# A change to a kernel

A Trainium2 kernel in raw Bass. Each change is traced through the code before it is run; then its result is given, and at the end why.

## The inputs

From the reference program:

~~~python
kernel_name = 'mk_vit_tower_d1_tok_img1024_r4_202159'
~~~

The reference program's inputs, by name, type and shape:

~~~text
x: float32 [64, 3, 96, 96]
L0_tok_ln1_g: float32 [768]
L0_tok_ln1_b: float32 [768]
L0_tok_W_proj: float32 [768, 256]
L0_tok_b_proj: float32 [256]
L0_tok_ln2_g: float32 [256]
L0_tok_ln2_b: float32 [256]
L0_tok_cls_token: float32 [1, 1, 256]
L0_tok_pos_emb: float32 [1, 37, 256]
L0_attn_Wq: float32 [256, 256]
L0_attn_bq: float32 [256]
L0_attn_Wk: float32 [256, 256]
L0_attn_bk: float32 [256]
L0_attn_Wv: float32 [256, 256]
L0_attn_bv: float32 [256]
L0_ffn_router_w: float32 [256, 8]
L0_ffn_router_b: float32 [8]
L0_ffn_w1: float32 [8, 256, 1024]
L0_ffn_b1: float32 [8, 1024]
L0_ffn_w2: float32 [8, 1024, 256]
L0_ffn_b2: float32 [8, 256]
L0_ffn_ln_g: float32 [256]
L0_ffn_ln_b: float32 [256]
~~~

## The kernel

This version passes the check below. Parts that the changes do not touch are left out, as marked.

~~~python
from contextlib import ExitStack
import concourse.bass as bass
from concourse import mybir
fp32 = mybir.dt.float32
fp32r = mybir.dt.float32r
bf16 = mybir.dt.bfloat16
i32 = mybir.dt.int32
u32 = mybir.dt.uint32
u16 = mybir.dt.uint16
ALU = mybir.AluOpType
ACT = mybir.ActivationFunctionType
AX = mybir.AxisListType
EPS = 1e-5
MASKED = -3.0e38
def rep(ap, dim, n):
    shape = list(ap.shape)
    shape[dim] = n
    return ap.broadcast_to(shape)
def vit_tower(nc, x, ln1_g, ln1_b, w_proj, b_proj, ln2_g, ln2_b, cls_token, pos_emb,
              wq_t, bq, wk_t, bk, wv_t, bv, router_w, router_b, w1, b1, w2, b2, ln_g, ln_b, out):
    IMAGES, PATCHES, PD = x.shape
    ED = w_proj.shape[1]
    L = PATCHES + 1
    PER = 128 // L
    P = 112
    TILES = -(-IMAGES // PER)
    LIVE_LAST = (IMAGES - PER * (TILES - 1)) * L
    PC = PD // 128
    EC = ED // 128
    E, _, HID = w1.shape
    HC = HID // 128
    CAP = int(IMAGES * L * 1.5 / E)
    JT = -(-CAP // P)
    SLOTS = JT * P
    COLS = E * JT
    EARLY = 16
    Q = 2 * TILES
    HALF = PD // 2
    WAYS = 16
    SHIFTS = [28, 24, 20, 16, 12, 8, 4, 0]
    XB_N = 4
    SKIP = 4096
    assert IMAGES * L + PER * L < SKIP
    assert Q + 2 < 64 and P <= 128
    KEYS = TILES * P
    ctx = ExitStack()
    with ctx:
        def sb(name, shape, dt=fp32):
            return ctx.enter_context(nc.sbuf_tensor(name, shape, dt))
        def sem(name):
            return ctx.enter_context(nc.semaphore(name))
        XW = 2 * ED + 1
        GC = 2 * ED
        x2_rows = nc.dram_tensor("x2_rows", [(Q + 2) * 128, XW], fp32, kind="Internal").ap()
        sums = nc.dram_tensor("sums", [1 + E * SLOTS, ED], fp32, kind="Internal").ap()
# ... lines 56 to 90 left out
        w2r = stage[:, EC * HID:2 * EC * HID].rearrange("p (k o) -> p k o", k=HC)
        rows = sb("rows", [P, max(3 * JT * ED, Q * (P + COLS) // 2)])
        sm, prev, fin = (rows[:, k * JT * ED:(k + 1) * JT * ED].rearrange("p (j f) -> p j f", j=JT) for k in range(3))
        ohlo = rows[:, 0:Q * P // 2].bitcast(bf16).rearrange("p (q c k) -> p q c k", c=P, k=2)
        ohhi = rows[:, Q * P // 2:Q * (P + COLS) // 2].bitcast(bf16).rearrange("p (q c k) -> p q c k", c=COLS, k=2)
        scratch128 = sb("scratch", [128, 14 * ED])
        scratch = scratch128[0:P, :]
        zero = sb("zero", [P, XW])
        keys = scratch128[:, 0:KEYS]
        wqs = scratch128[:, 0:EC * ED].rearrange("p (c e) -> p c e", c=EC)
        wks = scratch128[:, EC * ED:2 * EC * ED].rearrange("p (c e) -> p c e", c=EC)
        bqrep = scratch128[:, 2 * EC * ED:2 * EC * ED + EC * P].rearrange("p (c r) -> p c r", c=EC)
        vrepa = scratch[:, 0:EARLY * 128].rearrange("p (t m) -> p t m", m=128)
        vrepb = scratch[:, KEYS:KEYS + (TILES - EARLY) * 128].rearrange("p (t m) -> p t m", m=128)
        xstat = sb("xstat", [P, 2, 6])
        xmv = sb("xmv", [P, 2])
        zstat = sb("zstat", [P, 6])
        zmv = sb("zmv", [P, 2])
        z2 = sb("z2", [P, ED])
# ... lines 110 to 130 left out
        H = held[:, 0:TILES * ED].rearrange("p (t f) -> p t f", t=TILES)
        xg = held[:, :].rearrange("p (s j f) -> p s j f", s=XB_N, j=JT)
        LG = sb("LG", [P, E, TILES])
# ... lines 134 to 139 left out
        dl = sb("dl", [P, TILES])
        ed = sb("ed", [P, TILES])
# ... lines 142 to 144 left out
        V = sb("V", [P, E, TILES])
        V2 = sb("V2", [P, E, TILES])
        pidx = sb("pidx", [128, 1], i32)
        NR = len(SHIFTS)
        wayi = sb("wayi", [128, 1], i32)
        magic = sb("magic", [128, 1])
        wsh = sb("wsh", [128, NR], i32)
        step2 = sb("step2", [128, NR + 1], i32)
        cand = sb("cand", [128, NR + 1], i32)
        rest = sb("rest", [128, NR], i32)
        thr = cand[:, NR:NR + 1]
        cnt = sb("cnt", [128, 1])
        won = sb("won", [128, 1], bf16)
# ... lines 158 to 174 left out
        iorow = sb("iorow", [P, P])
        locen = sb("locen", [P, P])
# ... lines 177 to 186 left out
        lotab = sb("lotab", [P, P, 2], bf16)
        hitab = sb("hitab", [P, COLS, 2], bf16)
        gidx = sb("gidx", [P, COLS], u32)
        didx = sb("didx", [P, COLS], u32)
        WS = EC * HID
        HB = 4 * WS
        XB = HB + 4 * SLOTS
# ... lines 194 to 200 left out
        junk = wproj.rearrange("p c e -> p (c e)")[:, 0:KEYS // 2].bitcast(bf16)
# ... lines 202 to 211 left out
        pz = ctx.enter_context(nc.psum_tensor("pz", [128, 2, 512], fp32))
        pall = ctx.enter_context(nc.psum_tensor("pall", [128, 6, 512], fp32))
        def bank(b):
            return pz[:, b, :] if b < 2 else pall[:, b - 2, :]
        def over_ways(a, b, of=None):
            of = V if of is None else of
            return rep(of[:, :, a:b].rearrange("p e (t a) -> p t e a", a=1), 3, WAYS)
        def by_pair(a, n):
            return rep(a.rearrange("p (q a k) -> p q a k", a=1, k=2), 2, n)
        def each_pair(tab, n):
            return rep(tab.rearrange("p (a c) k -> p a c k", a=1), 1, n)
        c_w = sem("c_w"); c_g = sem("c_g"); c_a = sem("c_a"); c_l = sem("c_l")
        c_pool = sem("c_pool"); c_dve = sem("c_dve"); c_idx = sem("c_idx"); c_pe = sem("c_pe")
# ... lines 225 to 236 left out
        t_sb = sem("t_sb"); v_sb = sem("v_sb"); s_ps = sem("s_ps"); s_msk = sem("s_msk"); s_nm0 = sem("s_nm0")
        s_nmx = sem("s_nmx")
        p_ok = sem("p_ok"); pT_ps = sem("pT_ps"); pT_sb = sem("pT_sb"); o_ps = sem("o_ps")
        r_inv = sem("r_inv"); g_h = sem("g_h"); g_st = sem("g_st"); g_mv = sem("g_mv")
        g_rs0 = sem("g_rs0"); g_rs = sem("g_rs"); g_nb = sem("g_nb"); x2_ok = sem("x2_ok")
        x2_out = [sem("x2_out0"), sem("x2_out1")]
        x2T_ps = sem("x2T_ps"); x2T_sb = sem("x2T_sb"); l_ps = sem("l_ps"); l_sb = sem("l_sb")
        d_seq = sem("d_seq")
        r_dl = sem("r_dl"); r_ed = sem("r_ed"); r_V = sem("r_V"); r_VT = sem("r_VT"); r_key = sem("r_key"); r_rep = sem("r_rep")
        r_won = sem("r_won"); r_tab = sem("r_tab")
        r_n = sem("r_n"); r_pick = sem("r_pick"); r_thr = sem("r_thr"); r_ge = sem("r_ge"); r_pos = sem("r_pos")
        r_lo = sem("r_lo"); r_val = sem("r_val"); r_list = sem("r_list"); r_idx = sem("r_idx")
        w1_in = [sem("w1_in0"), sem("w1_in1")]; w2_in = [sem("w2_in0"), sem("w2_in1")]
        w1_hi = sem("w1_hi"); w1_lo = sem("w1_lo"); w2_hi = sem("w2_hi"); w2_lo = sem("w2_lo")
        g_col = sem("g_col"); y_k = sem("y_k"); yt_sb = sem("yt_sb")
        g_in = [[sem(f"g_in{a}_{b}") for b in range(JT)] for a in range(XB_N)]
        p_in = [sem(f"p_in{b}") for b in range(JT)]
        gT_ps = sem("gT_ps"); x_hi = sem("x_hi"); x_lo = sem("x_lo"); h_hi = sem("h_hi")
        h_lo = sem("h_lo"); u_ps = sem("u_ps"); u_sb = sem("u_sb")
# ... lines 256 to 262 left out
        def live(t):
            return not isinstance(t, int) or 0 <= t < TILES
        def need(eng, s, n):
            if not isinstance(n, int) or n > 0:
                eng.wait_ge(s, n)
        ROOTS = [[(0, JT)]] * (E - 1) + [[(a, a + 2) for a in range(0, JT, 2)]]
        def roots(e, j):
            return e + 1 + (j // 2 if e == E - 1 else 0)
        turn = {}
        def plain(eng, *waits):
            for w, n in waits:
                need(eng, w, n)
            if not isinstance(waits[0][1], int):
                if eng.engine not in turn:
                    turn[eng.engine] = sem(f"turn_{len(turn)}")
                eng.sem_inc(turn[eng.engine], 1)
        N_W, N_G, N_A, N_L = 16 * 4, 16 * 4 * PER, 16 * 8, 16 * 4
        SKEW = 6
        STEPS = TILES + SKEW
        def pipeline(eng, step, lo_, hi_, first=0):
            assert (hi_ - lo_) % 4 == 0
            for i in range(first, lo_):
                step(i, i % 4)
            with eng.Fori(0, (hi_ - lo_) // 4) as j:
                for k in range(4):
                    step(j * 4 + lo_ + k, (lo_ + k) % 4)
            for i in range(hi_, STEPS):
                step(i, i % 4)
        def at(t):
            return t if isinstance(t, int) else bass.ds(t, 1)
        def tile_of(buf, t):
            if isinstance(t, int):
                return buf[:, t, :]
            return buf[:, bass.ds(t, 1), :].rearrange("p a f -> p (a f)")
        def col(buf, t):
            return buf[:, t:t + 1] if isinstance(t, int) else buf[:, bass.ds(t, 1)]
        @block.sync
        def _(sp):
            def load_x(t, slot):
                n = min(PER, IMAGES - PER * t) if isinstance(t, int) else PER
                for m in range(PER):
                    if m < n:
                        src = x[PER * t + m] if isinstance(t, int) else \
                            x[bass.ds(t * PER + m, 1)].rearrange("a r f -> (a r) f")
                        sp.dma_start(xin[m * L + 1:(m + 1) * L, slot, :], src).then_inc(x_in[slot], 16)
# ... lines 308 to 310 left out
            def store_gates(a, b):
                for k in range(2):
                    sp.dma_start(gate_v[:, k, a:b], gate[:, k, a:b], allow_slow_non_contiguous=True).then_inc(g_col, 16)
# ... lines 314 to 316 left out
            def load(done, dst_, src):
                sp.dma_start(dst_, src).then_inc(done, 16)
# ... lines 319 to 335 left out
            def step(i, slot):
# ... lines 337 to 342 left out
                if live(t):
                    need(sp, x2_ok, t + 1)
                    dram = x2_v[:, 2 * t:2 * t + 2, :] if isinstance(t, int) else x2_v[:, bass.ds(t * 2, 2), :]
                    sp.dma_start(dram, rep(x2[:, par:par + 1, :], 1, 2)).then_inc(x2_out[par], 16)
                if isinstance(i, int) and i == 1:
                    load(c_l, lng[:, :], rep(ln_g, 0, P))
                    load(c_l, lnb[:, :], rep(ln_b, 0, P))
                    load(c_l, b1t[:, :], b1)
                    sp.dma_start(b2t[:, :], b2.rearrange("a (k p) -> p (a k)", p=128),
                                 allow_slow_non_contiguous=True).then_inc(c_l, 16)
                if isinstance(i, int) and i == 2:
                    sp.wait_ge(s_xz, 5)
# ... lines 355 to 357 left out
                    sp.dma_start(x2_rows.rearrange("(q p) f -> q p f", p=128)[:, P:128, :],
                                 rep(zero[0:Q + 2, 0:XW].rearrange("q (a f) -> q a f", a=1), 1, 128 - P)).then_inc(s_fill, 16)
                t = i - 6
                if live(t):
                    need(sp, hb, t + 1)
                    tile = H[:, t:t + 1, :] if isinstance(t, int) else H[:, bass.ds(t, 1), :]
                    dram = hb_v[:, 2 * t:2 * t + 2, :] if isinstance(t, int) else hb_v[:, bass.ds(t * 2, 2), :]
                    sp.dma_start(dram, rep(tile, 1, 2)).then_inc(h_out, 16)
                    n = LIVE_LAST if isinstance(t, int) and t == TILES - 1 else PER * L
                    dram = out[PER * L * t:PER * L * t + n, :] if isinstance(t, int) else out[bass.ds(t * (PER * L), n), :]
                    sp.dma_start(dram, tile[0:n, :, :].rearrange("p a f -> p (a f)")).then_inc(o_pre, 16)
            pipeline(sp, step, 9, 17)
            HALF_H, HALF_K = HID // 2, HC // 2
            def load_w1(e, h):
                cols = slice(h * HALF_H, (h + 1) * HALF_H)
                sp.dma_start(w1r[:, :, cols], w1[e].rearrange("(c p) h -> p c h", p=128)[:, :, cols])\
                    .then_inc(w1_in[h], 16)
            def load_w2(e, h):
                ks = slice(h * HALF_K, (h + 1) * HALF_K)
                sp.dma_start(w2r[:, ks, :], w2[e].rearrange("(k p) o -> p k o", p=128)[:, ks, :])\
                    .then_inc(w2_in[h], 16)
# ... lines 379 to 384 left out
            for a, b, n in ((0, EARLY, 1), (EARLY, TILES, 2)):
                sp.wait_ge(r_V, n)
                store_gates(a, b)
            sums_v = sums[1:1 + E * SLOTS, :].rearrange("(c p) f -> p c f", p=P)
            def store_sums(e):
                sp.wait_ge(y_sb, (e + 1) * JT)
                sp.dma_start(sums_v[:, e * JT:(e + 1) * JT, :], sm[:, :, :]).then_inc(s_out, 16)
# ... lines 392 to 409 left out
        def _(act):
            def load(done, dst_, src):
                nc.scalar.dma_start(dst_, src).then_inc(done, 16)
# ... lines 413 to 415 left out
            load(c_w, bproj[:, :], b_proj)
            act.wait_ge(c_pool, 1)
            nc.scalar.copy(ones2[:, :], onesrow[:, 0:P])
            def norm_x(t, slot):
                need(act, x_nb, t + 1)
                need(act, xT_ps, t)
                nc.scalar.activation(xn, xin[:, slot, :], ACT.Identity, bias=rs[:, 0, 2:3],
                                     scale=rs[:, 0, 1:2]).then_inc(x_n, 1)
            def high_x(t):
                need(act, xT_ps, t + 1)
                need(act, z_ps, t)
                nc.scalar.copy(xnTh.rearrange("p (b r) -> p b r", b=2), pz[:, :, 0:3 * P]).then_inc(xT_sb, 1)
            act.wait_ge(c_w, N_W)
            for c in range(PC):
# ... lines 430 to 434 left out
            def step(i, slot):
# ... lines 436 to 438 left out
                if live(t):
                    need(act, x2T_ps, t + 1)
                    need(act, l_ps, t)
                    nc.scalar.copy(x2T[:, :], bank(3)[:, 256:256 + EC * P]).then_inc(x2T_sb, 1)
                t = i + 1
                if live(t):
                    high_x(t)
                if isinstance(i, int) and i == 0:
                    act.wait_ge(c_wT, 2)
                    nc.scalar.copy(wqs[:, :, :], bank(3)[:, 0:EC * ED].rearrange("p (c e) -> p c e", c=EC)).then_inc(c_ws, 1)
                    nc.scalar.copy(wks[:, :, :], bank(4)[:, 0:EC * ED].rearrange("p (c e) -> p c e", c=EC)).then_inc(c_ws, 1)
                t = i - 3
                if live(t):
                    need(act, pT_ps, t + 1)
                    need(act, o_ps, t)
                    nc.scalar.copy(probT[:, :], bank(5)[0:P, 128:128 + P]).then_inc(pT_sb, 1)
                t = i - 2
                if live(t):
# ... lines 457 to 463 left out
                if live(t):
                    plain(act, (x1T_ps, t - 1), (h_nb, t + 1))
                    nc.scalar.activation(x1[:, odd, :], tile_of(H, t), ACT.Identity, bias=rs[:, 2, 2:3],
                                         scale=rs[:, 2, 1:2]).then_inc(x1_ok, 1)
                t = i - 5
                if live(t):
# ... lines 470 to 473 left out
                if live(t):
                    plain(act, (z_2, t + 1), (z_rs, t + 1))
                    nc.scalar.activation(tile_of(H, t), z2[:, :], ACT.Copy, scale=rs[:, 1, 1:2]).then_inc(z_sc, 1)
                if isinstance(i, int) and i == 1:
                    act.wait_ge(c_qk, 1)
                    nc.scalar.copy(wqk[:, :, :], bank(3)[:, 0:EC * ED].rearrange("p (c e) -> p c e", c=EC)).then_inc(c_tv, 1)
                    nc.scalar.copy(tb[:, :], bank(4)[:, 0:EC]).then_inc(c_tv, 1)
                    nc.scalar.copy(wv[:, :, ED], bank(4)[:, EC:2 * EC]).then_inc(c_tv, 1)
                    nc.scalar.copy(bvb[:, ED:ED + 1], bank(4)[0:P, 2 * EC:2 * EC + 1]).then_inc(c_tv, 1)
                t = i + 2
                if live(t):
                    norm_x(t, (slot + 2) % 4)
                t = i - 4
                if live(t):
                    plain(act, (x2T_ps, t - 1), (x2_out[par], 16 * (t // 2) if isinstance(t, int) else (t - par) * 8),
                          (g_nb, t + 1))
                    nc.scalar.activation(x2[:, par, :], tile_of(H, t), ACT.Identity, bias=rs[:, 3, 2:3],
                                         scale=rs[:, 3, 1:2]).then_inc(x2_ok, 1)
                t = i - 1
                if live(t):
                    need(act, x1T_ps, t + 1)
                    need(act, s_ps, t - 1)
                    nc.scalar.copy(x1T[:, odd, :], bank(6)[:, 0:EC * P]).then_inc(x1T_sb, 1)
                t = i - 2
                if live(t):
                    need(act, s_nmx, t + 1)
                    need(act, pT_ps, t)
                    need(act, g_h, t - 1)
                    nc.scalar.activation(prob[:, :], masked[:, :], ACT.Exp, bias=nmax[:, 0:1], scale=1.0 / ED,
                                         accum_out=psumr[:, par:par + 1]).then_inc(p_ok, 1)
                if isinstance(i, int) and i == TILES + 2:
                    act.wait_ge(r_dl, 1)
                    nc.scalar.activation(ed[:, 0:EARLY], dl[:, 0:EARLY], ACT.Exp).then_inc(r_ed, 1)
            pipeline(act, step, 6, 18)
            act.wait_ge(r_V, 1)
            nc.scalar.copy(vrepa.rearrange("p t (e w) -> p t e w", w=WAYS), over_ways(0, EARLY)).then_inc(r_rep, 1)
            act.wait_ge(r_dl, 2)
            nc.scalar.activation(ed[:, EARLY:TILES], dl[:, EARLY:TILES], ACT.Exp).then_inc(r_ed, 1)
            act.wait_ge(r_VT, 1)
            nc.scalar.copy(keys[:, 0:8 * P].rearrange("p (b r) -> p b r", b=2), pz[:, :, 0:4 * P]).then_inc(r_key, 1)
            nc.scalar.copy(keys[:, 8 * P:16 * P].rearrange("p (b r) -> p b r", b=2), pall[:, 0:2, 0:4 * P])\
                .then_inc(r_key, 1)
            act.wait_ge(r_VT, 2)
            nc.scalar.copy(keys[:, 16 * P:19 * P], pall[:, 2, 0:3 * P]).then_inc(r_key, 1)
            act.wait_ge(c_pool, 4)
            nc.scalar.copy(hitab[:, :, :], rep(iorow[:, 0:COLS].rearrange("p (c a) -> p c a", a=1), 2, 2)).then_inc(r_tab, 1)
            nc.scalar.copy(lotab[:, :, :], rep(locen[:, :].rearrange("p (c a) -> p c a", a=1), 2, 2)).then_inc(r_tab, 1)
            act.wait_ge(c_l, N_L)
            def w1_high(e, pr):
                act.wait_ge(w1_in[pr // 2], 16 * (e + 1))
                need(act, u_ps, (e - 1) * HC + 2 * pr + 2)
                cols = slice(pr * 256, (pr + 1) * 256)
                nc.scalar.copy(w1h[:, :, cols], w1r[:, :, cols]).then_inc(w1_hi, 1)
            def w2_high(e, pr):
                act.wait_ge(w2_in[pr // 2], 16 * (e + 1))
                need(act, y_k, (e - 1) * HC + 2 * pr + 2)
                ks = slice(2 * pr, 2 * pr + 2)
                nc.scalar.copy(w2h[:, ks, :], w2r[:, ks, :]).then_inc(w2_hi, 1)
            def x_high(e):
                act.wait_ge(gT_ps, e + 1)
                nc.scalar.copy(xgh[:, e % 2, :, :], pall[:, 4:6, 0:SLOTS]).then_inc(x_hi, 1)
            def gelu(e, k):
                u = e * HC + k
                act.wait_ge(u_ps, u + 1)
                need(act, h_lo, u - 1)
                nc.scalar.activation(hr[:, k % 2, :], bank(k % 2)[:, 0:SLOTS], ACT.Gelu,
                                     bias=col(b1t, u)).then_inc(u_sb, 1)
            def y_transposed(e):
                act.wait_ge(y_k, (e + 1) * HC)
                need(act, y_ps, 2 * e)
                for o in range(EC):
                    nc.scalar.activation(yT[:, o, :], pall[:, 2 * (e % 2) + o, 0:SLOTS], ACT.Identity,
                                         bias=col(b2t, e * EC + o)).then_inc(yt_sb, 1)
            def h_high(e, k):
                act.wait_ge(u_sb, e * HC + k + 1)
                nc.scalar.copy(hh[:, k % 2, :], hr[:, k % 2, :]).then_inc(h_hi, 1)
            for pr in range(2):
                w1_high(0, pr)
                w2_high(0, pr)
            nc.scalar.activation(warm[:, :], ed[:, 0:1], ACT.Gelu)
            x_high(0)
            for e in range(E):
                for k in range(HC):
                    gelu(e, k)
                    h_high(e, k)
                    if k == 0 and e > 0:
                        y_transposed(e - 1)
                    if k == 5 and e + 1 < E:
# ... lines 562 to 568 left out
        def _(pe):
            pe.wait_ge(c_pool, 1)
            pe.wait_ge(c_w, N_W)
            pe.wait_ge(c_dve, 1)
# ... lines 573 to 576 left out
            def turn_x(t):
                need(pe, x_n, t + 1)
                need(pe, xT_lo, t)
                for c in range(PC):
                    m = nc.tensor.transpose(bank(c // 3)[:, (c % 3) * P:(c % 3 + 1) * P],
                                            xn[:, c * 128:(c + 1) * 128], ident[0:P, 0:P])
                m.then_inc(xT_ps, 1)
# ... lines 584 to 693 left out
            pipeline(pe, step, 9, 21)
            pe.wait_ge(r_rep, 1)
            for t in range(EARLY):
                m = nc.tensor.transpose(bank(t // 4)[:, t % 4 * P:(t % 4 + 1) * P], vrepa[:, t, :], ident[0:P, 0:P])
            m.then_inc(r_VT, 1)
            for t in range(TILES - EARLY):
                if t % 3 == 0:
                    pe.wait_ge(r_rep, 2 + t // 3)
                m = nc.tensor.transpose(bank(4 + t // 3)[:, t % 3 * P:(t % 3 + 1) * P], vrepb[:, t, :], ident[0:P, 0:P])
                if t % 3 == 2:
                    m.then_inc(r_VT, 1)
            pe.wait_ge(r_key, 4)
            pe.wait_ge(c_pool, 4)
            for r in range(NR):
                pe.wait_ge(r_won, r + 1)
                nc.tensor.matmul(bank(r % 2)[:, 0:1], grp[:, :], won[:, :], start=True, stop=True).then_inc(r_n, 1)
            pe.wait_ge(r_pick, 1)
            nc.tensor.matmul(bank(2)[0:P, 0:E], onesf[:, 0:P], thrrow[:, :], start=True, stop=True).then_inc(r_thr, 1)
            pe.wait_ge(r_ge, 1)
            gev = ge[:, :, :, :].rearrange("p e s t -> p (e s t)")
            n = 2 * E * TILES
# ... lines 715 to 728 left out
            def gathered(e):
                need(pe, y_sb, (e - 1) * JT)
                need(pe, x_lo, e)
                for j in range(JT):
                    pe.wait_ge(g_in[e % XB_N][j], 16 * (e // XB_N + 1))
                    for c in range(EC):
                        m = nc.tensor.transpose(pall[:, 4 + c, j * P:(j + 1) * P],
                                                xg[:, e % XB_N, j, c * 128:(c + 1) * 128], ident[0:P, 0:P])
                m.then_inc(gT_ps, 1)
# ... lines 738 to 751 left out
            def project(e, k):
                if k == 0:
                    need(pe, yt_sb, EC * (e - 1))
                if k % 2 == 0:
                    pe.wait_ge(w2_lo, 4 * e + k // 2 + 1)
                pe.wait_ge(h_lo, e * HC + k + 1)
                for o in range(EC):
                    for n, (w, hs) in enumerate(((w2h, hh), (w2h, hl), (w2l, hh))):
                        m = nc.tensor.matmul(pall[:, 2 * (e % 2) + o, 0:SLOTS], w[:, k, o * 128:(o + 1) * 128],
                                             hs[:, k % 2, :], start=(k == 0 and n == 0),
                                             stop=(k == HC - 1 and n == 2))
                m.then_inc(y_k, 1)
            def by_slot(e):
                pe.wait_ge(yt_sb, EC * (e + 1))
                if e + 1 < E:
                    pe.wait_ge(x_lo, e + 2)
                for j in range(JT):
                    for o in range(EC):
                        at_ = (j % 2) * ED + o * 128
                        m = nc.tensor.transpose(pall[0:P, 4 + j // 2, at_:at_ + 128],
                                                yT[:, o, j * P:(j + 1) * P], ident[:, :])
                    if j % 2:
                        m.then_inc(y_ps, 1)
# ... lines 775 to 790 left out
        def _(dve):
            V_ = nc.vector
# ... lines 793 to 801 left out
            def link(inst):
                nonlocal seq
                seq += 1
                inst.then_inc(d_seq, 1)
                dve.wait_ge(d_seq, seq)
            def search_tables():
                V_.memset(magic[:, :], 2.0 ** 23)
                dve.wait_ge(c_idx, 1)
                link(V_.tensor_scalar(wayi[:, :], pidx[:, :], WAYS - 1, None, ALU.bitwise_and))
                link(V_.tensor_scalar(wsh[:, 0:1], wayi[:, :], 4, None, ALU.min))
                for r in range(1, NR):
                    V_.tensor_scalar(wsh[:, r:r + 1], wayi[:, :], SHIFTS[r], None, ALU.logical_shift_left)
                link(V_.tensor_scalar(cand[:, 0:1], wsh[:, 0:1], SHIFTS[0], None, ALU.logical_shift_left))
                for r in range(NR):
                    m = V_.scalar_tensor_tensor(step2[:, r + 1:r + 2], magic[:, :].bitcast(i32), SHIFTS[r],
                                                wsh[:, r:r + 1] if r else cand[:, 0:1],
                                                ALU.logical_shift_left, ALU.bitwise_xor)
                link(m)
                link(V_.tensor_tensor(step2[:, 1:NR], step2[:, 1:NR], wsh[:, 1:NR], ALU.bitwise_xor))
            search_tables()
            dve.wait_ge(c_w, N_W)
            dve.wait_ge(c_pool, 1)
            V_.tensor_copy(ln1bb[:, :, :], rep(ln1b[:, :].rearrange("p (c a) -> p c a", a=1), 2, 2)).then_inc(c_dve, 1)
            def stats_x(t, slot):
                need(dve, x_mv, t)
                if isinstance(t, int):
                    n = sum(min(PER, IMAGES - PER * s) for s in range(slot, t + 1, 4))
                    dve.wait_ge(x_in[slot], 16 * n)
                else:
                    dve.wait_ge(x_in[slot], (t - slot + 4) * (48 // 4))
                for hlf in range(2):
                    m = V_.bn_stats(xstat[:, hlf, :], xin[:, slot, hlf * HALF:(hlf + 1) * HALF])
                m.then_inc(x_st, 1)
            def aggr_x(t):
                plain(dve, (x_st, t + 1), (x_nb, t))
                V_.bn_aggr(xmv[:, :], xstat[:, :, :].rearrange("p a b -> p (a b)")).then_inc(x_mv, 1)
            def low_x(t):
                need(dve, xT_sb, t + 1)
                V_.tensor_tensor(xnTl.rearrange("p (b r) -> p b r", b=2), pz[:, :, 0:3 * P],
                                 xnTh.bitcast(fp32).rearrange("p (b r) -> p b r", b=2),
                                 ALU.subtract).then_inc(xT_lo, 1)
# ... lines 843 to 853 left out
            V_.tensor_tensor(zb[:, :], zb[:, :], zbh[:, :].bitcast(fp32), ALU.subtract).then_inc(c_zb, 1)
            V_.tensor_scalar(zbm[:, :], zbh[:, :].bitcast(fp32), ident[0:2, 0:1], None, ALU.mult).then_inc(c_zb, 1)
            dve.wait_ge(c_zb, 4)
            V_.scalar_tensor_tensor(zbias[:, :], zb[:, :], ident[0:2, 1:2], zbm[:, :], ALU.mult, ALU.add)\
# ... lines 858 to 862 left out
            def over_e(a):
                return a.rearrange("p e t -> p t e")
            def per_tile(a):
                return rep(a.rearrange("p (a t) -> p a t", a=1), 1, E)
            def best(a, b, k):
# ... lines 868 to 879 left out
                else:
                    V_.tensor_tensor(dl[:, a:b], m12[:, 1, a:b], m12[:, 0, a:b], ALU.subtract).then_inc(r_dl, 1)
            def gates(a, b, n):
                dve.wait_ge(r_ed, n)
                link(V_.tensor_scalar(dl[:, a:b], ed[:, a:b], 1.0, None, ALU.add))
                link(V_.reciprocal(gate[:, 0, a:b], dl[:, a:b]))
# ... lines 886 to 889 left out
                if a:
                    for h in range(2):
                        c, d = a + 3 * h, a + 3 * h + 3
                        V_.tensor_tensor(vrepb[:, 3 * h:3 * h + 3, :].rearrange("p t (e w) -> p t e w", w=WAYS),
                                         over_ways(c, d), over_ways(c, d, V2), ALU.add).then_inc(r_rep, 1)
                    dve.wait_ge(r_rep, 3)
                V_.tensor_tensor(V[:, :, a:b], V[:, :, a:b], V2[:, :, a:b], ALU.add).then_inc(r_V, 1)
            def step(i, slot):
                par = slot % 2
# ... lines 899 to 932 left out
                if live(t):
                    if isinstance(t, int) and t == 0:
                        dve.wait_ge(c_tv, 4)
                        dve.wait_ge(c_pool, 2)
                    need(dve, v_ps, t + 1)
                    need(dve, o_ps, t - 1)
# ... lines 939 to 975 left out
                if isinstance(i, int) and i == 5:
                    dve.wait_ge(c_pool, 4)
                    V_.tensor_copy(code[:, :].bitcast(u16), codef[:, :])
                if isinstance(i, int) and i in (TILES, TILES + 1):
                    dve.wait_ge(l_sb, EARLY)
                    best(0, EARLY, i - TILES)
                if isinstance(i, int) and i == TILES + 3:
                    gates(0, EARLY, 1)
            pipeline(dve, step, 6, 18)
            dve.wait_ge(l_sb, TILES)
            for k in range(2):
                best(EARLY, TILES, k)
            gates(EARLY, TILES, 2)
            BIG = 1.5 * 2.0 ** 23
            V_.tensor_scalar(hibase[:, :], f12[:, :, :].rearrange("p k t -> p (k t)"), -float(JT), BIG + JT * E,
                             ALU.mult, ALU.add)
            dve.wait_ge(r_VT, 3)
            V_.tensor_copy(keys[:, 19 * P:22 * P], pall[:, 3, 0:3 * P]).then_inc(r_key, 1)
            dve.wait_ge(r_key, 4)
            for r, sh in enumerate(SHIFTS):
                link(V_.tensor_scalar(junk, keys, cand[:, r:r + 1].bitcast(fp32), None, ALU.is_ge, ALU.add,
                                      accum_out=cnt[:, 0:1]))
                V_.tensor_scalar(won[:, :], cnt[:, 0:1], CAP - 0.5, None, ALU.is_ge).then_inc(r_won, 1)
                link(V_.tensor_tensor(rest[:, r:r + 1], cand[:, r:r + 1], step2[:, r + 1:r + 2], ALU.bitwise_xor))
                dve.wait_ge(r_n, r + 1)
                link(V_.scalar_tensor_tensor(cand[:, r + 1:r + 2], bank(r % 2)[:, 0:1].bitcast(i32), sh,
                                             rest[:, r:r + 1], ALU.logical_shift_left, ALU.bitwise_xor))
            V_.tensor_scalar(thrrow[:, :], pick[:, :], thr.bitcast(fp32), None, ALU.mult).then_inc(r_pick, 1)
            dve.wait_ge(r_thr, 1)
            thre = rep(bank(2)[0:P, 0:E].rearrange("p (e a) -> p e a", a=1), 2, TILES)
            V_.tensor_tensor(ge[:, :, 0, :], V[:, :, :], thre, ALU.is_gt)
            V_.tensor_tensor(ge[:, :, 1, :], V[:, :, :], thre, ALU.is_equal).then_inc(r_ge, 1)
            dve.wait_ge(r_pos, 1)
            n = 2 * E * TILES
            link(V_.tensor_tensor_scan(tincl[:, :], keep0[:, :, :].rearrange("p e t -> p (e t)"),
                                       bank(4)[0:P, 0:n], 0.0, ALU.mult, ALU.add))
# ... lines 1012 to 1023 left out
            link(V_.tensor_tensor(hib[:, :], hib[:, :], hibase[:, :], ALU.subtract))
            dve.wait_ge(r_tab, 2)
            link(V_.tensor_tensor(ohhi, by_pair(hi[:, :], COLS), each_pair(hitab[:, :, :], Q // 2), ALU.is_equal))
            V_.tensor_tensor(ohval[:, :, :, :], ohhi, by_pair(code[:, :], COLS), ALU.mult).then_inc(r_val, 1)
            link(V_.scalar_tensor_tensor(lo[:, :], hib[:, :], -float(P), s12f, ALU.mult, ALU.add))
            for h in range(2):
                qs = slice(h * Q // 4, (h + 1) * Q // 4)
                V_.tensor_tensor(ohlo[:, qs, :, :], by_pair(lo[:, h * Q // 2:(h + 1) * Q // 2], P),
                                 each_pair(lotab[:, :, :], Q // 4), ALU.is_equal).then_inc(r_lo, 1)
            V_.scalar_tensor_tensor(prow[:, :, :], f12[:, :, :], -float(SLOTS), s12[:, :, :], ALU.mult, ALU.add)
            V_.tensor_scalar(held2[:, :, :], s12[:, :, :], 0.0, None, ALU.not_equal)
# ... lines 1035 to 1043 left out
            V_.tensor_tensor(ohval2[:, :, :, :], ohhi, by_pair(code2[:, :, :].rearrange("p k t -> p (k t)"), COLS),
                             ALU.mult).then_inc(r_part, 1)
            def w1_low(e, pr):
                dve.wait_ge(w1_hi, 4 * e + pr + 1)
                cols = slice(pr * 256, (pr + 1) * 256)
                V_.tensor_tensor(w1l[:, :, cols], w1r[:, :, cols], w1h[:, :, cols].bitcast(fp32), ALU.subtract)\
                    .then_inc(w1_lo, 1)
            def w2_low(e, pr):
                dve.wait_ge(w2_hi, 4 * e + pr + 1)
                ks = slice(2 * pr, 2 * pr + 2)
                V_.tensor_tensor(w2l[:, ks, :], w2r[:, ks, :], w2h[:, ks, :].bitcast(fp32), ALU.subtract)\
                    .then_inc(w2_lo, 1)
# ... lines 1056 to 1072 left out
            def h_low(e, k):
                dve.wait_ge(h_hi, e * HC + k + 1)
                V_.tensor_tensor(hl[:, k % 2, :], hr[:, k % 2, :], hh[:, k % 2, :].bitcast(fp32), ALU.subtract)\
                    .then_inc(h_lo, 1)
            def x_low(e):
                dve.wait_ge(x_hi, e + 1)
                V_.tensor_tensor(xgl[:, e % 2, :, :], pall[:, 4:6, 0:SLOTS], xgh[:, e % 2, :, :].bitcast(fp32),
                                 ALU.subtract).then_inc(x_lo, 1)
            def row_sum(e, j):
# ... lines 1082 to 1088 left out
                if e == 0:
                    V_.tensor_scalar(sm[:, j, :], ps, gate_col, None, ALU.mult).then_inc(y_sb, 1)
                else:
                    dve.wait_ge(p_in[j], 16 * e)
                    V_.scalar_tensor_tensor(sm[:, j, :], ps, gate_col, prev[:, j, :], ALU.mult, ALU.add).then_inc(y_sb, 1)
            def row_stats(e, j):
                n = e * JT + j
                dve.wait_ge(y_sb, n + 1)
                need(dve, f_mv, n - j)
                V_.bn_stats(fstat[:, j, :], sm[:, j, :]).then_inc(f_st, 1)
            def row_mean(e, j):
                dve.wait_ge(f_st, e * JT + j + 1)
                need(dve, f_ok, e * JT)
                V_.bn_aggr(fmv[:, j, :], fstat[:, j, :]).then_inc(f_mv, 1)
            def row_diff(e, j):
                dve.wait_ge(f_mv, e * JT + j + 1)
                if j == 0:
                    need(dve, o_out, 16 * JT * e)
                V_.scalar_tensor_tensor(fin[:, j, :], sm[:, j, :], fmv[:, j, 0:1], lng[:, :],
                                        ALU.subtract, ALU.mult).then_inc(f_d, 1)
            def row_final(e, j):
                dve.wait_ge(f_d, e * JT + j + 1)
                dve.wait_ge(f_rs, roots(e, j))
                V_.scalar_tensor_tensor(fin[:, j, :], fin[:, j, :], frs[:, 1, j:j + 1], xg[:, e % XB_N, j, ED:GC],
                                        ALU.mult, ALU.add).then_inc(f_ok, 1)
# ... lines 1114 to 1157 left out
        def _(pool):
            G = nc.gpsimd
            p_seq = sem("p_seq")
            seq = 0
            def link(inst):
                nonlocal seq
                seq += 1
                inst.then_inc(p_seq, 1)
                pool.wait_ge(p_seq, seq)
# ... lines 1167 to 1170 left out
            G.affine_select(out=ident[:, :], in_=ident[:, :], compare_op=ALU.not_equal, fill=1.0, base=0,
                            pattern=[[-1, 128]], channel_multiplier=1).then_inc(c_pool, 1)
            link(G.memset(amask[:, :], MASKED))
            for m in range(PER):
# ... lines 1175 to 1181 left out
            G.affine_select(out=amask[:, :], in_=amask[:, :], compare_op=ALU.not_equal, fill=MASKED, base=0,
                            pattern=[[-1, P]], channel_multiplier=1).then_inc(c_pool, 1)
            pool.wait_ge(c_pool, 2)
            def rstd(slot, mv, ready, n, mid, done):
                plain(pool, (ready, n))
                G.tensor_scalar(rs[:, slot, 0:1], mv[:, 1:2], EPS, None, ALU.add).then_inc(mid, 1)
                need(pool, mid, n)
                G.tensor_tensor(rs[:, slot, 1:2], rs[:, slot, 0:1], neghalf[:, :], ALU.pow).then_inc(done, 1)
            def scaled(slot, mv, ready, n, mid, done, nb):
                rstd(slot, mv, ready, n, mid, done)
                plain(pool, (done, n))
                G.tensor_scalar(rs[:, slot, 2:3], mv[:, 0:1], rs[:, slot, 1:2], -1.0, ALU.mult, ALU.mult).then_inc(nb, 1)
            def scale_x(t):
                need(pool, x_n, t)
                scaled(0, xmv, x_mv, t + 1, x_rs0, x_rs, x_nb)
            for t in range(3):
                scale_x(t)
            def masks_table():
# ... lines 1200 to 1211 left out
                G.affine_select(out=pick[:, :], in_=onesf[:, 0:E], compare_op=ALU.is_equal, fill=0.0, base=0,
                                pattern=[[-WAYS, E]], channel_multiplier=1).then_inc(c_pool, 1)
            def live_table():
                link(G.memset(valid[:, :], 1.0))
                G.affine_select(out=valid[:, TILES - 1:TILES], in_=valid[:, TILES - 1:TILES], compare_op=ALU.is_gt,
                                fill=0.0, base=LIVE_LAST, pattern=[[0, 1]], channel_multiplier=-1)
                G.affine_select(out=valid[:, 0:TILES - 1], in_=valid[:, 0:TILES - 1], compare_op=ALU.is_gt,
                                fill=0.0, base=PER * L, pattern=[[0, TILES - 1]], channel_multiplier=-1)
                link(G.memset(keep0[:, :, :], 1.0))
                G.memset(keep0[:, :, 0:1], 0.0)
            def index_table():
                f = dict(allow_small_or_imprecise_dtypes=True)
                G.iota(erev[:, :, :], [[-1, E], [0, TILES]], base=E, channel_multiplier=0, **f)
                G.iota(iorow[:, :], [[1, P]], base=0, channel_multiplier=0, **f)
                link(G.iota(locen[:, :], [[1, P]], base=0, channel_multiplier=0, **f))
                G.tensor_scalar(locen[:, :], locen[:, :], 1.0, -(P - 1) / 2.0, ALU.mult, ALU.add)
                G.iota(codef[:, :], [[128, 2], [256, TILES]], base=66 * 128, channel_multiplier=1, **f).then_inc(c_pool, 1)
            def step(i, slot):
                t = i - 1
# ... lines 1231 to 1266 left out
            def gather(e):
                for j in range(JT):
                    k = e * JT + j
                    pool.indirect_dma_start(
                        xg[:, e % XB_N, j, :], None, x2_rows,
                        bass.IndirectOffsetOnAxis(ap=gidx[:, k:k + 1], axis=0)).then_inc(g_in[e % XB_N][j], 16)
            def gather_sums(e):
                pool.wait_ge(s_out, 16 * e)
                for j in range(JT):
                    k = e * JT + j
                    pool.indirect_dma_start(
                        prev[:, j, :], None, sums[0:1 + e * SLOTS, :],
                        bass.IndirectOffsetOnAxis(ap=sidx[:, k:k + 1], axis=0)).then_inc(p_in[j], 16)
            def root(e, g):
                a, b = ROOTS[e][g]
                pool.wait_ge(f_mv, e * JT + b)
                G.tensor_scalar(frs[:, 0, a:b], fmv[:, a:b, 1], EPS, None, ALU.add).then_inc(f_rs0, 1)
                pool.wait_ge(f_rs0, e + 1 + g)
                G.tensor_tensor(frs[:, 1, a:b], frs[:, 0, a:b], rep(neghalf[:, :], 1, b - a), ALU.pow).then_inc(f_rs, 1)
            def scatter(e):
                need(pool, o_out, 16 * JT * e)
                for j in range(JT):
                    k = e * JT + j
                    n = min(P, CAP - j * P)
                    pool.wait_ge(f_ok, k + 1)
                    pool.indirect_dma_start(
                        out, bass.IndirectOffsetOnAxis(ap=didx[0:n, k:k + 1], axis=0), fin[0:n, j, :], None,
                        bounds_check=IMAGES * L - 1, oob_is_err=False).then_inc(o_out, 16)
# ... lines 1295 to 1309 left out
def kernel(**inputs):
# ... lines 1311 to 1314 left out
    B, C, S, _ = a["x"].shape
    ED = a["L0_tok_W_proj"].shape[1]
    n = round((a["L0_tok_pos_emb"].shape[1] - 1) ** 0.5)
    p = S // n
    E, D, HID = a["L0_ffn_w1"].shape
# ... lines 1320 to 1336 left out
    ins = [nc.dram_tensor(k, v_.shape, mybir.dt.from_np(v_.dtype), kind="ExternalInput").ap()
           for k, v_ in arrays.items()]
    out = nc.dram_tensor("out", (B * (n * n + 1), ED), fp32, kind="ExternalOutput").ap()
# ... lines 1340 to 1343 left out
~~~

## The check

Each version is built for the chip and then run in the instruction-level simulator with its race detector on. The run must end, and the outputs must be finite and agree with the reference within bounds. A version can fail by a data race, a semaphore race, a deadlock, NaN or inf, wrong values, a read of memory that it has not written, or a refusal by the build. The simulator fills memory that was never written with NaN and refuses most reads of bytes that still belong to an earlier tile. The race detector takes semaphore waits and drains, with what follows from them, as order. Queue order serves between TensorE's matmuls and transposes, except in the row-tile case below; on another engine it does not order a compute instruction's write after an earlier compute instruction's read, whatever the distance. It also counts as data races, when nothing orders them, two engines on one PSUM bank and 32-partition quadrant, reads included; two matmuls from different row tiles of one tiling mode into one bank and quadrant; and two Pool instructions in which different Q7 cores both read or both write the same 16 partitions, the cores being counted from each operand's start partition. A wait on an engine's compute instruction covers its earlier compute instructions. Most reads of SBUF or PSUM bytes last written under another tensor's name are refused, padding included.

## Change 1, to the kernel above

~~~diff
--- before.py
+++ after.py
@@ -97,6 +97,16 @@
         scratch = scratch128[0:P, :]
         zero = sb("zero", [P, XW])
         keys = scratch128[:, 0:KEYS]
+        A_TILES = 2 * CAP // (PER * L)
+        A_COLS = A_TILES * P
+        assert A_TILES * PER * L == 2 * CAP and A_COLS % 2 == 0
+        keysa = sb("keysa", [128, A_COLS])
+        keysa_live = keysa[:, :].rearrange("p (t r) -> p t r", t=A_TILES)[:, :, 0:PER * L]
+        junka = sb("junka", [128, A_TILES * PER * L], bf16)
+        junka_v = junka[:, :].rearrange("p (t r) -> p t r", t=A_TILES)
+        canda = sb("canda", [128, 1])
+        canda0 = sb("canda0", [128, 1])
+        signs = sb("signs", [128, 1])
         wqs = scratch128[:, 0:EC * ED].rearrange("p (c e) -> p c e", c=EC)
         wks = scratch128[:, EC * ED:2 * EC * ED].rearrange("p (c e) -> p c e", c=EC)
         bqrep = scratch128[:, 2 * EC * ED:2 * EC * ED + EC * P].rearrange("p (c r) -> p c r", c=EC)
@@ -243,7 +253,8 @@
         x2T_ps = sem("x2T_ps"); x2T_sb = sem("x2T_sb"); l_ps = sem("l_ps"); l_sb = sem("l_sb")
         d_seq = sem("d_seq")
         r_dl = sem("r_dl"); r_ed = sem("r_ed"); r_V = sem("r_V"); r_VT = sem("r_VT"); r_key = sem("r_key"); r_rep = sem("r_rep")
-        r_won = sem("r_won"); r_tab = sem("r_tab")
+        r_won = sem("r_won"); r_odd = sem("r_odd"); r_cand = sem("r_cand"); r_ca = sem("r_ca")
+        r_sgn = sem("r_sgn"); r_tab = sem("r_tab")
         r_n = sem("r_n"); r_pick = sem("r_pick"); r_thr = sem("r_thr"); r_ge = sem("r_ge"); r_pos = sem("r_pos")
         r_lo = sem("r_lo"); r_val = sem("r_val"); r_list = sem("r_list"); r_idx = sem("r_idx")
         w1_in = [sem("w1_in0"), sem("w1_in1")]; w2_in = [sem("w2_in0"), sem("w2_in1")]
@@ -505,20 +516,6 @@
                     act.wait_ge(r_dl, 1)
                     nc.scalar.activation(ed[:, 0:EARLY], dl[:, 0:EARLY], ACT.Exp).then_inc(r_ed, 1)
             pipeline(act, step, 6, 18)
-            act.wait_ge(r_V, 1)
-            nc.scalar.copy(vrepa.rearrange("p t (e w) -> p t e w", w=WAYS), over_ways(0, EARLY)).then_inc(r_rep, 1)
-            act.wait_ge(r_dl, 2)
-            nc.scalar.activation(ed[:, EARLY:TILES], dl[:, EARLY:TILES], ACT.Exp).then_inc(r_ed, 1)
-            act.wait_ge(r_VT, 1)
-            nc.scalar.copy(keys[:, 0:8 * P].rearrange("p (b r) -> p b r", b=2), pz[:, :, 0:4 * P]).then_inc(r_key, 1)
-            nc.scalar.copy(keys[:, 8 * P:16 * P].rearrange("p (b r) -> p b r", b=2), pall[:, 0:2, 0:4 * P])\
-                .then_inc(r_key, 1)
-            act.wait_ge(r_VT, 2)
-            nc.scalar.copy(keys[:, 16 * P:19 * P], pall[:, 2, 0:3 * P]).then_inc(r_key, 1)
-            act.wait_ge(c_pool, 4)
-            nc.scalar.copy(hitab[:, :, :], rep(iorow[:, 0:COLS].rearrange("p (c a) -> p c a", a=1), 2, 2)).then_inc(r_tab, 1)
-            nc.scalar.copy(lotab[:, :, :], rep(locen[:, :].rearrange("p (c a) -> p c a", a=1), 2, 2)).then_inc(r_tab, 1)
-            act.wait_ge(c_l, N_L)
             def w1_high(e, pr):
                 act.wait_ge(w1_in[pr // 2], 16 * (e + 1))
                 need(act, u_ps, (e - 1) * HC + 2 * pr + 2)
@@ -529,6 +526,34 @@
                 need(act, y_k, (e - 1) * HC + 2 * pr + 2)
                 ks = slice(2 * pr, 2 * pr + 2)
                 nc.scalar.copy(w2h[:, ks, :], w2r[:, ks, :]).then_inc(w2_hi, 1)
+            act.wait_ge(r_V, 1)
+            nc.scalar.copy(vrepa.rearrange("p t (e w) -> p t e w", w=WAYS), over_ways(0, EARLY)).then_inc(r_rep, 1)
+            act.wait_ge(r_dl, 2)
+            nc.scalar.activation(ed[:, EARLY:TILES], dl[:, EARLY:TILES], ACT.Exp).then_inc(r_ed, 1)
+            nc.scalar.activation(signs[:, :], canda0[:, :], ACT.Sign)
+            act.wait_ge(r_VT, 1)
+            nc.scalar.copy(keys[:, 0:8 * P].rearrange("p (b r) -> p b r", b=2), pz[:, :, 0:4 * P]).then_inc(r_key, 1)
+            nc.scalar.copy(keys[:, 8 * P:16 * P].rearrange("p (b r) -> p b r", b=2), pall[:, 0:2, 0:4 * P])\
+                .then_inc(r_key, 1)
+            act.wait_ge(r_VT, 2)
+            nc.scalar.copy(keys[:, 16 * P:19 * P], pall[:, 2, 0:3 * P]).then_inc(r_key, 1)
+            def signs_of(r):
+                act.wait_ge(r_cand, r + 1)
+                need(act, r_sgn, r)
+                nc.scalar.activation(canda[:, :], cand[:, r:r + 1].bitcast(fp32), ACT.Copy, scale=2.0 ** 64).then_inc(r_ca, 1)
+                act.wait_ge(r_ca, r + 1)
+                need(act, r_won, r)
+                nc.scalar.activation(junka_v, keysa_live, ACT.Sign, bias=canda[:, 0:1], scale=-2.0 ** 64,
+                                     accum_out=signs[:, 0:1]).then_inc(r_sgn, 1)
+            act.wait_ge(r_odd, 1)
+            for r in range(NR - 1):
+                signs_of(r)
+                if r >= 3:
+                    (w2_high if r % 2 == 0 else w1_high)(0, (r - 3) // 2)
+            act.wait_ge(c_pool, 4)
+            nc.scalar.copy(hitab[:, :, :], rep(iorow[:, 0:COLS].rearrange("p (c a) -> p c a", a=1), 2, 2)).then_inc(r_tab, 1)
+            nc.scalar.copy(lotab[:, :, :], rep(locen[:, :].rearrange("p (c a) -> p c a", a=1), 2, 2)).then_inc(r_tab, 1)
+            act.wait_ge(c_l, N_L)
             def x_high(e):
                 act.wait_ge(gT_ps, e + 1)
                 nc.scalar.copy(xgh[:, e % 2, :, :], pall[:, 4:6, 0:SLOTS]).then_inc(x_hi, 1)
@@ -547,9 +572,6 @@
             def h_high(e, k):
                 act.wait_ge(u_sb, e * HC + k + 1)
                 nc.scalar.copy(hh[:, k % 2, :], hr[:, k % 2, :]).then_inc(h_hi, 1)
-            for pr in range(2):
-                w1_high(0, pr)
-                w2_high(0, pr)
             nc.scalar.activation(warm[:, :], ed[:, 0:1], ACT.Gelu)
             x_high(0)
             for e in range(E):
@@ -811,7 +833,9 @@
                 link(V_.tensor_scalar(wsh[:, 0:1], wayi[:, :], 4, None, ALU.min))
                 for r in range(1, NR):
                     V_.tensor_scalar(wsh[:, r:r + 1], wayi[:, :], SHIFTS[r], None, ALU.logical_shift_left)
-                link(V_.tensor_scalar(cand[:, 0:1], wsh[:, 0:1], SHIFTS[0], None, ALU.logical_shift_left))
+                V_.memset(canda0[:, :], 0.0)
+                V_.tensor_scalar(cand[:, 0:1], wsh[:, 0:1], SHIFTS[0], None, ALU.logical_shift_left).then_inc(r_cand, 1)
+                dve.wait_ge(r_cand, 1)
                 for r in range(NR):
                     m = V_.scalar_tensor_tensor(step2[:, r + 1:r + 2], magic[:, :].bitcast(i32), SHIFTS[r],
                                                 wsh[:, r:r + 1] if r else cand[:, 0:1],
@@ -991,15 +1015,24 @@
                              ALU.mult, ALU.add)
             dve.wait_ge(r_VT, 3)
             V_.tensor_copy(keys[:, 19 * P:22 * P], pall[:, 3, 0:3 * P]).then_inc(r_key, 1)
+            dve.wait_ge(r_key, 1)
+            V_.tensor_scalar(keysa[:, :].bitcast(i32), keys[:, 0:A_COLS].bitcast(i32), 1, None, ALU.bitwise_or).then_inc(r_odd, 1)
             dve.wait_ge(r_key, 4)
             for r, sh in enumerate(SHIFTS):
-                link(V_.tensor_scalar(junk, keys, cand[:, r:r + 1].bitcast(fp32), None, ALU.is_ge, ALU.add,
-                                      accum_out=cnt[:, 0:1]))
-                V_.tensor_scalar(won[:, :], cnt[:, 0:1], CAP - 0.5, None, ALU.is_ge).then_inc(r_won, 1)
+                if r < NR - 1:
+                    link(V_.tensor_scalar(junk[:, A_COLS:KEYS], keys[:, A_COLS:KEYS], cand[:, r:r + 1].bitcast(fp32), None,
+                                          ALU.is_ge, ALU.add, accum_out=cnt[:, 0:1]))
+                    dve.wait_ge(r_sgn, r + 1)
+                    V_.tensor_scalar(won[:, :], cnt[:, 0:1], 2.0, signs[:, 0:1], ALU.mult, ALU.is_ge).then_inc(r_won, 1)
+                else:
+                    link(V_.tensor_scalar(junk, keys, cand[:, r:r + 1].bitcast(fp32), None, ALU.is_ge, ALU.add,
+                                          accum_out=cnt[:, 0:1]))
+                    V_.tensor_scalar(won[:, :], cnt[:, 0:1], CAP - 0.5, None, ALU.is_ge).then_inc(r_won, 1)
                 link(V_.tensor_tensor(rest[:, r:r + 1], cand[:, r:r + 1], step2[:, r + 1:r + 2], ALU.bitwise_xor))
                 dve.wait_ge(r_n, r + 1)
-                link(V_.scalar_tensor_tensor(cand[:, r + 1:r + 2], bank(r % 2)[:, 0:1].bitcast(i32), sh,
-                                             rest[:, r:r + 1], ALU.logical_shift_left, ALU.bitwise_xor))
+                V_.scalar_tensor_tensor(cand[:, r + 1:r + 2], bank(r % 2)[:, 0:1].bitcast(i32), sh,
+                                        rest[:, r:r + 1], ALU.logical_shift_left, ALU.bitwise_xor).then_inc(r_cand, 1)
+                dve.wait_ge(r_cand, r + 2)
             V_.tensor_scalar(thrrow[:, :], pick[:, :], thr.bitcast(fp32), None, ALU.mult).then_inc(r_pick, 1)
             dve.wait_ge(r_thr, 1)
             thre = rep(bank(2)[0:P, 0:E].rearrange("p (e a) -> p e a", a=1), 2, TILES)
~~~

### Trace

1. The diff, hunk by hunk.
   - Tables: new `keysa`, view `keysa_live`, `junka`/`junka_v`, `canda`, `canda0`, `signs`, plus an assert on `A_TILES`.
   - Semaphores: `r_odd`, `r_cand`, `r_ca`, `r_sgn`.
   - ACT queue: the key-copy block moves below the `w1_high`/`w2_high` definitions. A warm Sign and `signs_of` are added. The four weight casts move inside the search loop, ahead of `hitab`/`lotab` and the `c_l` wait.
   - The old `for pr in range(2)` loop is removed.
   - `search_tables`: memset of `canda0`; the `link` on `cand[:, 0:1]` becomes `r_cand`.
   - DVE search: a wait `r_key` 1, the write of `keysa`, a split count for rounds 0 to 6, and `r_cand` in place of the last `link`.

2. Sizes. `(t - slot + 4) * (48 // 4)` fits PER = 3. The key copies end at `22 * P`, so TILES = 22. L = 37 gives PER*L = 111 under P = 112. With 64 images and E = 8 (128 columns of 16 ways), CAP = int(64*37*1.5/8) = 444. Then A_TILES = 888 // 111 = 8, A_COLS = 896, and 8*111 = 888 = 2*CAP, so the assert holds. KEYS = 2464. Growth is 3584 + 1776 + 12 bytes per partition before padding. The SBUF total cannot be formed because most allocations are left out.

3. Arithmetic of the split. Does `2*cnt >= signs` equal `count >= 444`? Over 888 live keys, S = (keys below) − (keys at or above), so the A count is (888 − S)/2. Adding cntB, the total reaches 444 exactly when 2*cntB >= S. Ties cannot give 0: `keysa` has its low bit set by `ALU.bitwise_or`, and for r = 0..6 the shifts are 28 down to 4, so `cand` is even. For non-negative keys, `key | 1 > cand` is then the same as `key >= cand`. Round 7 keeps the full count. The parts of the gate code that form V are left out, but V carries top-two gate values. The arithmetic closes under that reading.

4. Scaling. The largest candidate is min(way,4)<<28 = 0x40000000 = 2.0, and 2.0*2^64 does not overflow. A zero key becomes pattern 1, which scales to 2^-85 and is normal. The Trainium skill's ScalarE page gives one fused multiply-add with one rounding, so the sign of the difference is kept. Row 111 of each A tile is skipped. A zero there counted only against a candidate of 0, where more than 444 keys count anyway. Closed.

5. Operands. The Sign input is [128, 8, 111] fp32 in SBUF, the output is the same shape in bf16, and the bias and accumulator are [128, 1] fp32. `psumr` is reused every second tile with no clear, so the accumulator output overwrites. DVE's bitwise operation runs on an i32 view of fp32 storage, and `won` takes one immediate and one fp32 pointer. Legal as far as the printed lines show. `canda0` is memset in `search_tables`, long before ACT passes `r_dl` 2, a later DVE increment.

6. Rewrites inside the search. `canda` at round r waits `r_sgn` r, after the previous Sign that read it. `signs` waits `r_won` r, after DVE read the previous sum. `junka` is covered by `r_sgn` too. The warm write to `signs` precedes the Copy that raises `r_ca`, and ACT waits `r_ca` 1 before the accumulating write. `cnt` is rewritten after `r_n`, which follows PE's wait on `r_won`. First trip: `r_cand` 1 from the tables, `r_ca` 1, `r_sgn` 1, `r_won` 1, `r_n` 1, `r_cand` 2. Trip 3: `r_cand` 4, `r_sgn` 4, `r_won` 4. Trip 6: `r_cand` 7, `r_sgn` 7, `r_won` 7. Round 7 needs no Sign. No cycle appears here.

7. Who fills `keys` before `keysa` is formed? The lines are `dve.wait_ge(r_VT, 3)`, then `V_.tensor_copy(keys[:, 19 * P:22 * P], ...).then_inc(r_key, 1)`, then the new `dve.wait_ge(r_key, 1)`, then `V_.tensor_scalar(keysa..., keys[:, 0:A_COLS]...)`. The columns read are 0..895, exactly `8 * P`, and ACT's first copy writes them with its own `.then_inc(r_key, 1)`. `r_key` therefore gets one increment from DVE and three from ACT. Every older wait on it was for 4, the total, which one order or another fills alike. The new wait asks for 1.

8. Can DVE's own increment meet that wait? It is issued directly before it. An order from elsewhere would be needed: ACT's first copy finishing before DVE gets past `r_VT` 3. PE raises `r_VT` to 1 after the `vrepa` transposes, then to 2 and 3 after `vrepb` groups that wait only `r_rep` 2 and 3. Those two come from DVE's gate code. PE waits `r_key` 4 only after all of these. So PE does not ask, before it raises `r_VT` to 3, whether ACT has copied banks 0 and 1.

9. Does another ACT signal reach DVE in time? `gates(EARLY, TILES, 2)` waits `r_ed` 2, raised by the second Exp. That Exp precedes the warm Sign, the wait for `r_VT` 1 and the first key copy, so it covers only `vrepa`. The omitted lines of `gates` run before DVE's `r_VT` 3 wait and would need a semaphore raised by the key copy. The copy's only printed increment is `r_key`. No order exists.

10. Consequence. With DVE's count first, `r_key` = 1 while ACT may still be writing `keys[:, 0:896]`, and DVE then reads half-written or older `scratch` bytes. With ACT first, the wait is met by the right increment, but only by timing. The warm Sign puts a possible table load (about 1.3 µs on the Trainium skill's ScalarE page, plus its drain) just ahead of ACT's copies, so the bad order is plausible. The wait can be met by increments of two engines with no order between them. The unordered read of `keys` follows from it.

11. Remaining places. Casts run at r = 3, 4, 5, 6: `w1_high(0,0)`, `w2_high(0,0)`, `w1_high(0,1)`, `w2_high(0,1)`, the removed loop's order. They wait `w1_in`/`w2_in`, whose issuing lines are partly left out. They do not read the `c_l` tables. `r_tab` comes later, but DVE waits it only after the search. PSUM banks 0 and 1 are still guarded by PE's `r_key` 4. No second fault shows.

12. Weighing. The search arithmetic and the new handshakes hold. The fault is `dve.wait_ge(r_key, 1)` on a semaphore that DVE itself has just raised and that ACT raises without order against it. The ambiguity is there on every schedule and is likely met at the wait, before the racing read of `keys`. The forecast is a semaphore race, with the data race on `keys[:, 0:896]` as the second name for the same fault.

Verdict before the run: it fails with a semaphore race (chance of passing: 6 in 100).

### Result

The version failed with a semaphore race.

~~~text
SemaphoreRace: DVE (I-4955) waits for semaphore $178 r_key >= 1, which can be met by Activation (I-1167) (incremented it to 1) and also by DVE (I-4953) (incremented it to 4): on hardware the wait may pass after either.
~~~

## Trying a fix

Steps 7 and 8 hold: Activation I-1167 is the first key copy, raising `r_key` to 1; DVE I-4953 is the columns `19 * P` copy, here raising it to 4; I-4955 is the new wait. DVE's increment must follow that wait.

~~~diff
--- before.py
+++ after.py
@@ -1015,7 +1015,7 @@
                              ALU.mult, ALU.add)
             dve.wait_ge(r_VT, 3)
-            V_.tensor_copy(keys[:, 19 * P:22 * P], pall[:, 3, 0:3 * P]).then_inc(r_key, 1)
             dve.wait_ge(r_key, 1)
             V_.tensor_scalar(keysa[:, :].bitcast(i32), keys[:, 0:A_COLS].bitcast(i32), 1, None, ALU.bitwise_or).then_inc(r_odd, 1)
+            V_.tensor_copy(keys[:, 19 * P:22 * P], pall[:, 3, 0:3 * P]).then_inc(r_key, 1)
             dve.wait_ge(r_key, 4)
             for r, sh in enumerate(SHIFTS):
~~~

Only ACT can now meet the wait for 1; its later two increments follow the first, and DVE's follows the wait. The copied columns 0 to 895 are exactly those that `keysa` reads. The total stays 4 for PE and DVE, ACT needs nothing from DVE's copy before its first one, and no space is added. The risk left is a hidden value fault in the Sign count or a data race behind left-out lines. Chance of passing: 87 in 100.

The patched version passed the check.

The pass confirms that the reordered wait, `keysa` write and copy satisfy the check, with the later waits for 4 unchanged; the patched version was not run on a chip. The patch cures the fault. It gives up DVE's freedom to copy columns `19 * P` onward before ACT's first copy ends. "DVE's increment must follow that wait" is too strong: a wait for 4 before `keysa` counts every increment too. No other printed place needs mending.

## Why change 1 failed

The rule comes from the message and from how a wait for at least a count is judged: among equal increments, such as those on `r_key`, one that the wait does not count is safe only when it is ordered after the wait, or after the increments that the wait counted. DVE's increment was neither. Before the change, `r_key` was waited for only at 4, the sum of all increments, so their order did not matter.

A chip could be harmed: if DVE's increment lands first, the wait passes while ACT may still be writing the columns, and `keysa` can take stale values. That follows from the code; the bad order was not run.

The trace in hindsight. The forecast was right. Steps 7 to 9 decided it: they counted the increments by engine and found no order between DVE's copy and ACT's first one. The result settles the wait in step 8; the data race named in steps 10 and 12 is the same fault's consequence and was not reported. Step 2 inferred 64 images and E = 8, and step 3 took the nature of V from the partly left-out `gates`. The patched version keeps the sign arithmetic and the handshakes of steps 3 to 6, and step 11's weight casts, so the simulator accepts them.

To carry over. When a change adds a partial-count wait on a semaphore that more than one engine or DMA increments, check which increments can meet that count. A wait for the full total does not depend on their order. A lower one is safe when it counts each DMA's increment in full or not at all, and each increment that it does not count is ordered after the wait, or after the increments that it counts.
